# Pacing of the indirect row scatters issued from the GpSimd queue in the routing phase

A Trainium2 kernel in raw Bass, reviewed for correctness before it was run.

## The reference

~~~python
import numpy as np
import jax
import jax.numpy as jnp
def _softmax(x, axis=-1):
    return jax.nn.softmax(x, axis=axis)
def _gelu(x):
    return jax.nn.gelu(x, approximate=True)
def _silu(x):
    return jax.nn.silu(x)
def _sigmoid(x):
    return jax.nn.sigmoid(x)
def _layernorm(x, axis=-1, eps=1e-05):
    m = jnp.mean(x, axis=axis, keepdims=True)
    v = jnp.var(x, axis=axis, keepdims=True)
    return (x - m) / jnp.sqrt(v + eps)
def _scatter_add(tgt, idx, src, axis=0):
    return tgt.at[idx].add(src)
def _segment_sum(src, seg, n):
    return jax.ops.segment_sum(src, seg, n)
kernel_name = 'mk_sandwich_d1_jaxref_r8_afa092'
def setup_inputs(seed: int=0):
    np.random.seed(seed)
    _w = jnp.asarray
    def _L0_attn_setup():
        import jax, jax.numpy as jnp
        import numpy as np
        B, S, E, H = (4, 512, 128, 16)
        D = E // H
        def _phi(x):
            return jax.nn.elu(x) + 1.0
        key = jax.random.key(seed)
        k1, k2, k3 = jax.random.split(key, 3)
        x = jax.random.normal(k1, (B, S, E), dtype=jnp.float32)
        W_qkv = jax.random.normal(k2, (E, 3 * E), dtype=jnp.float32) * E ** (-0.5)
        b_qkv = jnp.zeros((3 * E,), dtype=jnp.float32)
        W_proj = jax.random.normal(k3, (E, E), dtype=jnp.float32) * E ** (-0.5)
        b_proj = jnp.zeros((E,), dtype=jnp.float32)
        return {'x': x, 'W_qkv': W_qkv, 'b_qkv': b_qkv, 'W_proj': W_proj, 'b_proj': b_proj}
    _L0_attn_in = _L0_attn_setup()
    def _L0_ffn_setup():
        import jax, jax.numpy as jnp
        import numpy as np
        EPS = 1e-05
        LN_EPS = 1e-05
        NUM_EXPERTS = 8
        TOP_K = 2
        HIDDEN = 128
        INTER = 256
        def _swiglu(x, wg, wu, wd):
            return jax.nn.silu(x @ wg) * (x @ wu) @ wd
        key = jax.random.key(seed)
        ks = jax.random.split(key, 10)
        B, S, H, I, E = (8, 512, HIDDEN, INTER, NUM_EXPERTS)
        std_h = 1.0 / np.sqrt(H)
        std_i = 1.0 / np.sqrt(I)
        return {'x': jax.random.normal(ks[0], (B, S, H), dtype=jnp.float32), 'ln_scale': jnp.ones((H,), dtype=jnp.float32), 'ln_bias': jnp.zeros((H,), dtype=jnp.float32), 'gate_w': jax.random.normal(ks[1], (E, H), dtype=jnp.float32) * 0.01, 'Wg': jax.random.normal(ks[2], (E, H, I), dtype=jnp.float32) * std_h, 'Wu': jax.random.normal(ks[3], (E, H, I), dtype=jnp.float32) * std_h, 'Wd': jax.random.normal(ks[4], (E, I, H), dtype=jnp.float32) * std_i, 'sWg': jax.random.normal(ks[5], (H, I), dtype=jnp.float32) * std_h, 'sWu': jax.random.normal(ks[6], (H, I), dtype=jnp.float32) * std_h, 'sWd': jax.random.normal(ks[7], (I, H), dtype=jnp.float32) * std_i}
    _L0_ffn_in = _L0_ffn_setup()
    _d = {'L0_attn_x': _L0_attn_in['x'], 'L0_attn_W_qkv': _L0_attn_in['W_qkv'], 'L0_attn_b_qkv': _L0_attn_in['b_qkv'], 'L0_attn_W_proj': _L0_attn_in['W_proj'], 'L0_attn_b_proj': _L0_attn_in['b_proj'], 'L0_ffn_ln_scale': _L0_ffn_in['ln_scale'], 'L0_ffn_ln_bias': _L0_ffn_in['ln_bias'], 'L0_ffn_gate_w': _L0_ffn_in['gate_w'], 'L0_ffn_Wg': _L0_ffn_in['Wg'], 'L0_ffn_Wu': _L0_ffn_in['Wu'], 'L0_ffn_Wd': _L0_ffn_in['Wd'], 'L0_ffn_sWg': _L0_ffn_in['sWg'], 'L0_ffn_sWu': _L0_ffn_in['sWu'], 'L0_ffn_sWd': _L0_ffn_in['sWd']}
    _x0 = _d['L0_attn_x']
    _d['L0_attn_x'] = jax.random.normal(jax.random.fold_in(jax.random.key(seed), 1), (8, 1024, 128), dtype=_x0.dtype)
    del _x0
    return _d
def reference(L0_attn_x, L0_attn_W_qkv, L0_attn_b_qkv, L0_attn_W_proj, L0_attn_b_proj, L0_ffn_ln_scale, L0_ffn_ln_bias, L0_ffn_gate_w, L0_ffn_Wg, L0_ffn_Wu, L0_ffn_Wd, L0_ffn_sWg, L0_ffn_sWu, L0_ffn_sWd):
    def _L0_attn_ref(x, W_qkv, b_qkv, W_proj, b_proj):
        import jax, jax.numpy as jnp
        import numpy as np
        B, S, E, H = (4, 512, 128, 16)
        D = E // H
        def _phi(x):
            return jax.nn.elu(x) + 1.0
        b, s, _ = x.shape
        qkv = (x @ W_qkv + b_qkv).reshape(b, s, 3, H, D)
        q, k, v = (qkv[:, :, 0], qkv[:, :, 1], qkv[:, :, 2])
        pq, pk = (_phi(q), _phi(k))
        kv = jnp.einsum('bshd,bshm->bhmd', pk, v)
        z = 1.0 / (jnp.einsum('bshd,bhd->bsh', pq, pk.sum(axis=1)) + 1e-06)
        attn = jnp.einsum('bshd,bhmd,bsh->bshm', pq, kv, z)
        attn = attn.reshape(b, s, H * D)
        _proj = attn @ W_proj + b_proj
        return attn
    def _L0_ffn_ref(x, ln_scale, ln_bias, gate_w, Wg, Wu, Wd, sWg, sWu, sWd):
        import jax, jax.numpy as jnp
        import numpy as np
        EPS = 1e-05
        LN_EPS = 1e-05
        NUM_EXPERTS = 8
        TOP_K = 2
        HIDDEN = 128
        INTER = 256
        def _swiglu(x, wg, wu, wd):
            return jax.nn.silu(x @ wg) * (x @ wu) @ wd
        B, S, H = x.shape
        xf = x.reshape(-1, H)
        mu = jnp.mean(xf, axis=-1, keepdims=True)
        var = jnp.var(xf, axis=-1, keepdims=True)
        xn = (xf - mu) * jax.lax.rsqrt(var + LN_EPS) * ln_scale + ln_bias
        logits = xn @ gate_w.T
        probs = jax.nn.softmax(logits, axis=-1)
        tk_probs, tk_idx = jax.lax.top_k(probs, TOP_K)
        tk_probs = tk_probs / (jnp.sum(tk_probs, axis=-1, keepdims=True) + EPS)
        onehot = tk_idx[..., None] == jnp.arange(NUM_EXPERTS)[None, None, :]
        w = jnp.sum(tk_probs[..., None] * onehot.astype(tk_probs.dtype), axis=1)
        out = _swiglu(xf, sWg, sWu, sWd)
        for e in range(NUM_EXPERTS):
            out = out + w[:, e:e + 1] * _swiglu(xf, Wg[e], Wu[e], Wd[e])
        return out.reshape(B, S, H)
    x = L0_attn_x
    x = x + _layernorm(_L0_attn_ref(_layernorm(x, axis=-1), L0_attn_W_qkv, L0_attn_b_qkv, L0_attn_W_proj, L0_attn_b_proj), axis=-1)
    x = x + _layernorm(_L0_ffn_ref(_layernorm(x, axis=-1), L0_ffn_ln_scale, L0_ffn_ln_bias, L0_ffn_gate_w, L0_ffn_Wg, L0_ffn_Wu, L0_ffn_Wd, L0_ffn_sWg, L0_ffn_sWu, L0_ffn_sWd), axis=-1)
    return x
_drawn_inputs = setup_inputs
def setup_inputs(seed=0):
    import zlib
    import numpy as np
    out = dict(_drawn_inputs(seed))
    spreads = {'L0_attn_b_qkv': (0.0, 0.1),
     'L0_attn_b_proj': (0.0, 0.1),
     'L0_ffn_ln_scale': (1.0, 0.2),
     'L0_ffn_ln_bias': (0.0, 0.1)}
    factors = {}
    for name, (base, spread) in spreads.items():
        noise = np.random.default_rng([zlib.crc32(name.encode()), seed]).standard_normal(out[name].shape)
        drawn = base * np.exp(spread * noise) if base else spread * noise
        out[name] = jnp.asarray(drawn.astype(out[name].dtype))
    for name, factor in factors.items():
        out[name] = (out[name] * factor).astype(out[name].dtype)
    return out
~~~

## The kernel before

This version passed the check below.

Parts that the change does not touch are left out, as marked.

~~~python
import concourse.bass as bass
from concourse import mybir
from contextlib import ExitStack
P = 128
E = 128
B, S = 8, 1024
NT = S // P
HEADS, D = 16, 8
INTER = 256
IC = INTER // P
NE = 8
TOK = B * S
CAP = TOK + P
ROW = E + 4
UNITS = 2 * TOK // P + NE
SLOTS = NE * CAP + NE * P
PADS = 2 * (NE * P + NE * P)
C_AHEAD = 3
C_ADD_AT = (11, 12)
POOL_ADDS = 6
C_GROUPS = ((0, 2, 8), (2, 2, 8), (4, 2, 8), (6, 1, 5), (7, 1, 5))
QU = 8
GROUPS = UNITS // QU
HALF = QU // 2
LN_EPS = 1e-5
EPS = 1e-5
SHIFT = 17
XNORM_AT = (12, 13, 14, 15, 16, 17, 18, 19, 24, 25, 26, 27, 28, 29, 30, 31, 32, 33, 34, 35, 36, 37, 38, 39, 40, 41, 42, 43, 44, 45, 46, 47, 48)
PHI_AT = (21, 23, 27, 30, 33, 35, 39)
WEIGHTS_AT = (23, 25, 28, 29, 33, 34, 36)
ROUTER_AT = (36, 43, 44, 45, 46, 47, 49, 50, 51, 52, 53, 54, 55, 56, 57, 58, 59, 60, 61, 62, 63, 65, 66, 67, 68, 69, 70, 71, 72, 73, 74)
PRODUCTS_AT = (50, 59, 74, 81)
SLOTS_AT = (75, 76, 77, 80)
XN_DVE = 1
RANK_AT = 4
SETUP_AT = (17, 22, 23, 24, 25, 26, 27, 28, 29, 30, 31, 32)
FIRST_XNORM = 3
STAGES = 7
LATE = 2
LATE_EARLY = 3
LATE_EARLY_AT = (23, 33)
COUNT_AT = 5
TABLE_AT = 4
PACK_AT = 5
XNT_AT = 6
Q_AT = 6
XN_AT = 5
DVE_PAIR = 252
KEEP = 2 * NT * E + NT
def program(nc, x, w_qkv, b_qkv, w_proj, b_proj, ln_scale, ln_bias, gate_w, wg, wu, wd, swg, swu, swd, out):
    f32, f32r, bf16, i32 = mybir.dt.float32, mybir.dt.float32r, mybir.dt.bfloat16, mybir.dt.int32
    ALU, ACT, AX = mybir.AluOpType, mybir.ActivationFunctionType, mybir.AxisListType
    ds = bass.ds
    x_v = x.rearrange("b (p t) f -> b p (t f)", t=NT)
    out_v = out.rearrange("b (p t) f -> b p (t f)", t=NT)
    slots_dram = nc.dram_tensor("slots_dram", (SLOTS, ROW), f32, kind="Internal").ap()
    routed_dram = nc.dram_tensor("routed_dram", (2 * TOK + PADS, E), f32, kind="Internal").ap()
    routed_v = routed_dram[0:2 * TOK, :].rearrange("(b p t) f -> b p (t f)", b=B, p=P)
    ctx = ExitStack()
    with ctx:
        def sb(name, shape, dt=f32):
            return ctx.enter_context(nc.sbuf_tensor(name, shape, dt))
        def pb(name):
            return ctx.enter_context(nc.psum_tensor(name, [P, 512], f32))
        def sem(name):
            return ctx.enter_context(nc.semaphore(name))
        wqkv = sb("wqkv", [P, 3 * E])
        wgu = [sb("wgu_hi", [P, NE, 2 * INTER], f32r), sb("wgu_lo", [P, NE, 2 * INTER], f32r)]
        wdn = sb("wdn", [P, NE, IC * E])
        swgu = sb("swgu", [P, 2 * INTER])
        swdn = sb("swdn", [P, IC * E])
        ident = sb("ident", [P, P])
        ones = sb("ones", [P, P])
        ones_bf = sb("ones_bf", [P, 512], bf16)
        tri = sb("tri", [P, P], bf16)
        head_mask = sb("head_mask", [P, HEADS])
        bias3 = sb("bias3", [P, 3 * E])
        bias_bf = sb("bias_bf", [P, 3 * E], bf16)
        bias_part = sb("bias_part", [P, 3 * E], bf16)
        bias_acc = sb("bias_acc", [P, 3 * E])
        gate_t = sb("gate_t", [P, NE])
        gate_s = sb("gate_s", [P, NE])
        gate_c = sb("gate_c", [P, NE])
        gate_b = sb("gate_b", [P, NE])
        ln_sc = sb("ln_sc", [P, 1])
        ln_bi = sb("ln_bi", [P, 1])
        ln_bi_w = sb("ln_bi_w", [P, P])
        minus1 = sb("minus1", [P, 1])
        rank_of = sb("rank_of", [P, NE])
        region = sb("region", [P, NE])
        tok2 = sb("tok2", [P, B * NT])
        powers = sb("powers", [P, QU])
        lower8 = sb("lower8", [P, NE, NE])
        unit_no = sb("unit_no", [P, UNITS])
        pad_rows = sb("pad_rows", [P, NE, ROW])
        keep = sb("keep", [P, B, KEEP])
        gu_stage = keep[:, B - 2:B, 0:NE // 2 * 2 * INTER]
        u_row = [sb(f"u_row{i}", [P, NT, ROW]) for i in range(2)]
        slot_i = [sb(f"slot_i{i}", [P, 2 * NT], i32) for i in range(2)]
        spare_rows = u_row[1]
        xn = sb("xn", [P, NT, E])
        xnT = sb("xnT", [P, S])
        q_e = sb("q_e", [P, 2, 512])
        k_e = sb("k_e", [P, 2, 2, E])
        pqT = sb("pqT", [P, S])
        pk = sb("pk", [P, NT, E])
        v1 = sb("v1", [P, NT, E + 1])
        kvm = sb("kvm", [P, E + HEADS])
        att = sb("att", [P, NT, E])
        zt = sb("zt", [P, 2, 2, HEADS])
        zr = sb("zr", [P, 2, 2, HEADS])
        nb_u = sb("nb_u", [P, NT])
        nb_x = sb("nb_x", [P, NT])
        uT = sb("uT", [P, S])
        st_a = sb("st_a", [P, NT, 6])
        st_1 = sb("st_1", [P, NT, 6])
        mv_a = sb("mv_a", [P, NT, 2])
        mv_u = sb("mv_u", [P, NT, 2])
        mv_1 = sb("mv_1", [P, NT, 2])
        ve = sb("ve", [P, 2 * NT])
        nt_ = sb("nt_", [P, 2 * NT])
        r_u = sb("r_u", [P, NT])
        r_ax = sb("r_ax", [P, 2 * NT])
        r_4 = sb("r_4", [P, NT])
        ve_u = sb("ve_u", [P, NT])
        ve_4 = sb("ve_4", [P, NT])
        nt_u = sb("nt_u", [P, NT])
        nt_4 = sb("nt_4", [P, NT])
        lg = sb("lg", [P, NT, NE])
        lg2 = sb("lg2", [P, NT, NE])
        cand = sb("cand", [P, NT, NE])
        oh1 = sb("oh1", [P, NT, NE])
        oh2 = sb("oh2", [P, NT, NE])
        oh_bf = sb("oh_bf", [P, NT, NE], bf16)
        total = sb("total", [P, NE])
        total_new = sb("total_new", [P, NE])
        total_bf = sb("total_bf", [P, NE], bf16)
        m1 = sb("m1", [P, NT])
        m2 = sb("m2", [P, NT])
        i1 = sb("i1", [P, NT])
        i2 = sb("i2", [P, NT])
        r_in = sb("r_in", [P, NT, NE + 1])
        r_exp = sb("r_exp", [P, NT, NE + 1])
        esum = sb("esum", [P, NT])
        den = sb("den", [P, NT])
        wden = sb("wden", [P, NT])
        pos = sb("pos", [P, NT, NE])
        slot_f = sb("slot_f", [P, 2 * NT])
        act_s = sb("act_s", [P, 2, 512])
        hid_s = sb("hid_s", [P, 2, 2, 512])
        act_g = sb("act_g", [P, 2, INTER])
        hid = sb("hid", [P, 2, INTER])
        hidT = sb("hidT", [P, 2, INTER])
        xb = u_row[0]
        yb = att
        xbT = [sb("xbT_hi", [P, 2, P], f32r), sb("xbT_lo", [P, 2, P], f32r)]
        yi = sb("yi", [P, QU], i32)
        other = sb("other", [P, QU])
        yw = sb("yw", [P, QU])
        cnt = sb("cnt", [P, NE])
        tl_i = sb("tl_i", [P, NE], i32)
        tl_s = sb("tl_s", [P, NE], i32)
        tl = sb("tl", [P, NE])
        tl8 = sb("tl8", [P, NE, NE])
        cum = sb("cum", [P, NE])
        gain = sb("gain", [P, NE])
        past = sb("past", [P, UNITS, NE])
        pk_sum = sb("pk_sum", [P, UNITS])
        pk_i = sb("pk_i", [P, UNITS], i32)
        unit_row = sb("unit_row", [P, UNITS], i32)
        unit_e = sb("unit_e", [P, 2 + UNITS])
        own_terms = sb("own_terms", [P, GROUPS, QU])
        own_f = sb("own_f", [P, GROUPS])
        own_i = sb("own_i", [P, GROUPS], i32)
        before_i = sb("before_i", [P, GROUPS], i32)
        unit_pack = sb("unit_pack", [P, GROUPS], i32)
        unit_ef = sb("unit_ef", [P, UNITS])
        unit_w = sb("unit_w", [P, UNITS], i32)
        pad_f = sb("pad_f", [P, NE])
        pad_i = sb("pad_i", [P, NE], i32)
        shift = sb("shift", [P, 2, 2 * NT])
        st_c = sb("st_c", [P, 2 * NT, 6])
        mv_c = sb("mv_c", [P, 2 * NT, 2])
        r_c = sb("r_c", [P, 2, 2 * NT])
        bank_t = [pb("bank_t0"), pb("bank_t1")]
        bank_p = [pb("bank_p0"), pb("bank_p1")]
        bank_g = [pb("bank_g0"), pb("bank_g1")]
        bank_h = [pb("bank_h0"), pb("bank_h1")]
        ring = [bank_g[0], bank_h[0], bank_g[1], bank_h[1]]
        w_loaded, sw_loaded, ew_loaded = sem("w_loaded"), sem("sw_loaded"), sem("ew_loaded")
        x_loaded = [sem("x_loaded0"), sem("x_loaded1")]
        consts = sem("consts")
        spare_in = sem("spare_in")
        setup = sem("setup")
        setup_ps = sem("setup_ps")
        attn_ps, xnT_ps, q_ps, kv_ps, sum_ps = sem("attn_ps"), sem("xnT_ps"), sem("q_ps"), sem("kv_ps"), sem("sum_ps")
        uT_ps, logit_ps, rank_ps = sem("uT_ps"), sem("logit_ps"), sem("rank_ps")
        gu_ps, ht_ps, y_ps, xbT_ps = sem("gu_ps"), sem("ht_ps"), sem("y_ps"), sem("xbT_ps")
        cnt_ps = sem("cnt_ps")
        sgate_ps, sup_ps, sy_ps = sem("sgate_ps"), sem("sup_ps"), sem("sy_ps")
        xnT_sb, q_exp, kv_exp, uT_sb, r_done = sem("xnT_sb"), sem("q_exp"), sem("kv_exp"), sem("uT_sb"), sem("r_done")
        xbT_hi = sem("xbT_hi")
        ssilu, sy_sb = sem("ssilu"), sem("sy_sb")
        silu, ht_sb, y_sb = sem("silu"), sem("ht_sb"), sem("y_sb")
        y_normed = sem("y_normed")
        pool_added = sem("pool_added")
        u_norm, x_norm = sem("u_norm"), sem("x_norm")
        u_dve, u_act, xn_dve, xn_act = sem("u_dve"), sem("u_act"), sem("xn_dve"), sem("xn_act")
        logit_read, rank_read = sem("logit_read"), sem("rank_read")
        dve = sem("dve")
        sp_passed = sem("sp_passed")
        dve_passed, pool_passed = sem("dve_passed"), sem("pool_passed")
        att_sb, pq_sb, pk_sb, kvm_sb = sem("att_sb"), sem("pq_sb"), sem("pk_sb"), sem("kvm_sb")
        x1_done = sem("x1_done")
        r_ready, oh_ready, slots_ready, rc_ready = sem("r_ready"), sem("oh_ready"), sem("slots_ready"), sem("rc_ready")
        hid_sb, xbT_lo, yi_sb = sem("hid_sb"), sem("xbT_lo"), sem("yi_sb")
        w_split = sem("w_split")
        shid_sb = sem("shid_sb")
        pads_ready, table_ready = sem("pads_ready"), sem("table_ready")
        res_ready = sem("res_ready")
        scattered = [sem("scattered0"), sem("scattered1")]
        pads_in = sem("pads_in")
        xb_in = [sem("xb_in0"), sem("xb_in1")]
        y_out = [sem("y_out0"), sem("y_out1")]
        stored = sem("stored")
        y0_in, y1_in = [sem(f"y0_in{b}") for b in range(B)], [sem(f"y1_in{b}") for b in range(B)]
        def of(b, n, k=0):
            return b * n + k
        def is_int(b):
            return isinstance(b, int)
        def late(b):
            return is_int(b) and b >= B - LATE
        def uT_at(b):
            return xnT if is_int(b) and b == B - 1 else uT
        def kept(b, a, z):
            return keep[:, ds(b, 1), a:z].rearrange("p b n -> p (b n)")
        def schedule(eng, step):
            for s in range(3):
                step(s, s % 2)
            with eng.Fori(0, (B - 4) // 2) as j:
                step(j * 2 + 3, 1)
                step(j * 2 + 4, 0)
            for s in range(B - 1, B + 2):
                step(s, s % 2)
        def has(b):
            return not is_int(b) or 0 <= b < B
        block = ctx.enter_context(nc.Block())
        @block.sync
        def _(sp):
            def load_x(b):
                if b >= 2:
                    sp.wait_ge(x_loaded[b % 2], 16 * (b // 2))
                sp.dma_start(kept(b, 0, NT * E), x_v[b, :, :]).then_inc(x_loaded[b % 2], 16)
            load_x(0)
            sp.dma_start(wqkv[:, :], w_qkv).then_inc(w_loaded, 16)
            for i in range(3):
                sp.dma_start(bias3[i:i + 1, :], b_qkv.rearrange("(a n) -> a n", a=1)).then_inc(w_loaded, 16)
            sp.dma_start(gate_t[:, :], gate_w.rearrange("e f -> f e"), allow_slow_non_contiguous=True).then_inc(w_loaded, 16)
            sp.dma_start(ln_sc[:, :], ln_scale.rearrange("(f a) -> f a", a=1)).then_inc(w_loaded, 16)
            sp.dma_start(ln_bi[:, :], ln_bias.rearrange("(f a) -> f a", a=1)).then_inc(w_loaded, 16)
            load_x(1)
            sp.dma_start(swgu[:, 0:INTER], swg).then_inc(sw_loaded, 16)
            sp.dma_start(swgu[:, INTER:2 * INTER], swu).then_inc(sw_loaded, 16)
            sp.dma_start(swdn[:, :].rearrange("p (c n) -> p c n", c=IC), swd.rearrange("(c p) n -> p c n", p=P)).then_inc(sw_loaded, 16)
            for h in range(2):
                e = slice(h * NE // 2, (h + 1) * NE // 2)
                stage = gu_stage[:, h, :].rearrange("p (e n) -> p e n", e=NE // 2)
                sp.dma_start(stage[:, :, 0:INTER], wg[e, :, :].rearrange("e p n -> p e n")).then_inc(ew_loaded, 16)
                sp.dma_start(stage[:, :, INTER:2 * INTER], wu[e, :, :].rearrange("e p n -> p e n")).then_inc(ew_loaded, 16)
            for e in range(NE):
                sp.dma_start(wdn[:, e, :].rearrange("p (c n) -> p c n", c=IC), wd[e, :, :].rearrange("(c p) n -> p c n", p=P)).then_inc(ew_loaded, 16)
            sp.wait_ge(consts, 1)
            sp.dma_start(slots_dram[NE * CAP:SLOTS, :].rearrange("(p e) n -> p (e n)", p=P),
                         spare_rows[:, :, :].rearrange("p e n -> p (e n)")).then_inc(spare_in, 16)
            for b in range(2, B):
                if b == B - 2:
                    sp.wait_ge(w_split, 4)
                load_x(b)
            sp.wait_ge(pads_ready, 1)
            for e in range(NE):
                row = sp.value_load(pad_i[0:1, e:e + 1], min_val=0, max_val=NE * CAP - P)
                sp.dma_start(slots_dram[ds(row, P), :], pad_rows[:, e, :]).then_inc(pads_in, 16)
            sp.wait_ge(table_ready, 1)
            sp.wait_ge(pads_in, 16 * NE)
            sp.wait_ge(spare_in, 16)
            for i in range(2):
                sp.wait_ge(scattered[i], 16 * 2 * NT * (B // 2))
            def load_unit(n, i):
                row = sp.value_load(unit_row[0:1, ds(n, 1)], min_val=0, max_val=SLOTS - P)
                sp.dma_start(xb[:, i, :], slots_dram[ds(row, P), :]).then_inc(xb_in[i // HALF], 16)
            for i in range(QU):
                load_unit(i, i)
            with sp.Fori(1, GROUPS) as j:
                for i in range(QU):
                    if i % HALF == 0:
                        sp.wait_ge(yi_sb, of(j, 2, i // HALF - 1))
                        sp.sem_inc(sp_passed, 1)
                    sp.wait_ge(xbT_ps, of(j, QU, i - QU + 1))
                    load_unit(j * QU + i, i)
            for b in range(B):
                if b < POOL_ADDS:
                    sp.wait_ge(pool_added, b + 1)
                else:
                    sp.wait_ge(res_ready, b - POOL_ADDS + 1)
                sp.dma_start(out_v[b, :, :], kept(b, 0, NT * E)).then_inc(stored, 16)
            sp.wait_ge(stored, 16 * B)
        @block.gpsimd
        def _(pool):
            g = nc.gpsimd
            n = [0]
            def link(ins):
                n[0] += 1
                ins.then_inc(setup, 1)
            link(g.memset(ident[:, :], 0.0))
            link(g.memset(ones[:, :], 1.0))
            link(g.memset(ones_bf[:, :], 1.0))
            link(g.memset(tri[:, :], 1.0))
            link(g.memset(head_mask[:, :], 1.0))
            link(g.memset(lower8[:, :, :], 1.0))
            link(g.memset(spare_rows[:, :, :], 0.0))
            link(g.memset(pad_rows[:, :, :], 0.0))
            link(g.memset(v1[:, :, E:E + 1], 1.0))
            link(g.memset(total[:, :], 0.0))
            link(g.memset(total_bf[:, :], 0.0))
            link(g.iota(rank_of[:, :], [[-1, NE]], base=NE, channel_multiplier=0, allow_small_or_imprecise_dtypes=True))
            for e in range(NE):
                link(g.memset(region[:, e:e + 1], float(e * CAP)))
            for i in range(QU):
                link(g.memset(powers[:, i:i + 1], float(NE ** i)))
            link(g.memset(unit_e[:, 0:2], 0.0))
            link(g.iota(tok2[:, :].rearrange("p (b t) -> p b t", b=B), [[2 * S, B], [2, NT]], base=0, channel_multiplier=2 * NT, allow_small_or_imprecise_dtypes=True))
            link(g.iota(unit_no[:, :], [[1, UNITS]], base=0, channel_multiplier=0, allow_small_or_imprecise_dtypes=True))
            pool.wait_ge(setup, n[0])
            link(g.affine_select(out=ident[:, :], in_=ident[:, :], compare_op=ALU.not_equal, fill=1.0, base=0, pattern=[[-1, P]], channel_multiplier=1))
            link(g.affine_select(out=tri[:, :], in_=tri[:, :], compare_op=ALU.is_gt, fill=0.0, base=0, pattern=[[1, P]], channel_multiplier=-1))
            link(g.affine_select(out=lower8[:, :, :], in_=lower8[:, :, :], compare_op=ALU.is_ge, fill=0.0, base=0, pattern=[[1, NE], [-1, NE]], channel_multiplier=0))
            link(g.affine_select(out=head_mask[:, :], in_=head_mask[:, :], compare_op=ALU.is_ge, fill=0.0, base=0, pattern=[[-D, HEADS]], channel_multiplier=1))
            link(g.iota(pad_rows[:, :, E:E + 1], [[2 * P, NE], [0, 1]], base=2 * TOK, channel_multiplier=2, allow_small_or_imprecise_dtypes=True))
            link(g.iota(spare_rows[:, :, E:E + 1], [[2, NE], [0, 1]], base=2 * TOK + 2 * NE * P, channel_multiplier=2 * NE, allow_small_or_imprecise_dtypes=True))
            pool.wait_ge(setup, n[0])
            g.affine_select(out=head_mask[:, :], in_=head_mask[:, :], compare_op=ALU.is_ge, fill=0.0, base=D - 1, pattern=[[D, HEADS]], channel_multiplier=-1).then_inc(consts, 1)
            pool.wait_ge(ew_loaded, 16 * (4 + NE))
            halves = [(gu_stage[:, h, :], [w[:, h * NE // 2:(h + 1) * NE // 2, :].rearrange("p e n -> p (e n)") for w in wgu]) for h in range(2)]
            for stage, (hi, _) in halves:
                g.tensor_copy(hi, stage).then_inc(w_split, 1)
            pool.wait_ge(w_split, 2)
            for stage, (hi, lo) in halves:
                g.tensor_tensor(lo, stage, hi.bitcast(f32), ALU.subtract).then_inc(w_split, 1)
            def scatter(k, par):
                pool.wait_ge(slots_ready, of(k, 1, 1))
                pool.sem_inc(pool_passed, 1)
                for t in range(NT):
                    for c in range(2):
                        g.indirect_dma_start(slots_dram, bass.IndirectOffsetOnAxis(ap=slot_i[par][:, c * NT + t:c * NT + t + 1], axis=0),
                                             u_row[par][:, t, :], None).then_inc(scattered[par], 16)
            with pool.Fori(0, B // 2) as j:
                scatter(j * 2, 0)
                scatter(j * 2 + 1, 1)
            def scatter_y(n_, i, half):
                pool.wait_ge(y_sb, n_ + 1)
                pool.wait_ge(yi_sb, half)
                pool.sem_inc(pool_passed, 1)
                g.indirect_dma_start(routed_dram, bass.IndirectOffsetOnAxis(ap=yi[:, i:i + 1], axis=0), yb[:, i, :], None).then_inc(y_out[i // HALF], 16)
            with pool.Fori(0, GROUPS) as j:
                for i in range(QU):
                    scatter_y(j * QU + i, i, j * 2 + (i // HALF + 1))
            for i in range(2):
                pool.wait_ge(y_out[i], 16 * HALF * (GROUPS))
            def add_rows(b, c, in_):
                pool.dma_start(kept(b, NT * E, 2 * NT * E).rearrange("p (t n) -> p t n", n=E), routed_v[b, :, :].rearrange("p (t c n) -> p t c n", c=2, n=E)[:, :, c, :],
                               accum_op=ALU.add).then_inc(in_[b], 16)
            for b in range(C_AHEAD):
                add_rows(b, 0, y0_in)
            for b in range(B):
                pool.wait_ge(y0_in[b], 16)
                add_rows(b, 1, y1_in)
                if b + C_AHEAD < B:
                    add_rows(b + C_AHEAD, 0, y0_in)
            for b in range(POOL_ADDS):
                pool.wait_ge(y_normed, b + 1)
                g.tensor_tensor(kept(b, 0, NT * E), kept(b, 0, NT * E), kept(b, NT * E, 2 * NT * E), ALU.add).then_inc(pool_added, 1)
        @block.tensor
        def _(pe):
            mm = nc.tensor.matmul
            pe.wait_ge(consts, 1)
            pe.wait_ge(setup_ps, 1)
            mm(bank_h[0][:, 0:NE], ones[:, :], gate_s[:, :], start=True, stop=True)
            mm(bank_h[0][:, NE:2 * NE], ln_bi_w[:, :], gate_t[:, :], start=True, stop=True).then_inc(setup_ps, 1)
            def attn(k, uses):
                pe.wait_ge(kvm_sb, of(k, 1, 1))
                pe.wait_ge(pq_sb, of(k, 2, 2))
                for i in uses:
                    if i < 2:
                        pe.wait_ge(pk_sb, of(k, 4, 4))
                    else:
                        pe.wait_ge(att_sb, of(k, 4, i - 1))
                    for h in range(2):
                        t = 2 * i + h
                        last = mm(bank_p[i % 2][:, 256 * h:256 * h + E + HEADS], pqT[:, t * P:(t + 1) * P], kvm[:, :], start=True, stop=True)
                    last.then_inc(attn_ps, 1)
            def transpose_xn(f):
                pe.wait_ge(xn_dve, of(f, 1, 1))
                pe.wait_ge(xn_act, of(f, 1, 1))
                for i in range(2):
                    if has(f - 2):
                        if i == 0:
                            pe.wait_ge(uT_sb, of(f, 2, -2))
                        else:
                            pe.wait_ge(rank_read, f - 1)
                    elif has(f - 1):
                        if i == 0:
                            pe.wait_ge(kvm_sb, f)
                        else:
                            pe.wait_ge(xnT_sb, 2 * f)
                    for t in range(4 * i, 4 * i + 4):
                        last = nc.tensor.transpose(bank_t[i][:, (t % 4) * P:(t % 4 + 1) * P], xn[:, t, :], ident[:, :])
                    last.then_inc(xnT_ps, 1)
            def queries(f):
                for i in range(2):
                    pe.wait_ge(xnT_sb, of(f, 2, i + 1))
                    if not is_int(f) or f > 0:
                        pe.wait_ge(att_sb, of(f, 4, i - 1))
                    mm(bank_p[i][:, :], bias_bf[:, 0:E], ones_bf[:, :], start=True, stop=False)
                    mm(bank_p[i][:, :], wqkv[:, 0:E], xnT[:, i * 512:(i + 1) * 512], start=False, stop=True).then_inc(q_ps, 1)
            def keys_values(f):
                for i in range(4):
                    if i < 2:
                        pe.wait_ge(pq_sb, of(f, 2, i + 1))
                    else:
                        pe.wait_ge(pk_sb, of(f, 4, i - 1))
                    for h in range(2):
                        t = 2 * i + h
                        o = bank_p[i % 2][:, 256 * h:256 * h + 256]
                        mm(o, ones_bf[:, 0:P], bias_bf[:, E:3 * E], start=True, stop=False)
                        last = mm(o, xnT[:, t * P:(t + 1) * P], wqkv[:, E:3 * E], start=False, stop=True)
                    last.then_inc(kv_ps, 1)
                for t in range(NT):
                    if t % 2 == 0:
                        pe.wait_ge(pk_sb, of(f, 4, t // 2 + 1))
                    last = mm(bank_t[0][:, 0:E + 1], pk[:, t, :], v1[:, t, :], start=t == 0, stop=t == NT - 1)
                last.then_inc(sum_ps, 1)
            def shared(m, par, stage):
                half = 1 if stage in (3, 5, 6) else 0
                H = m * 2 + half
                k = par * 2 + half
                first = is_int(m) and m == 0 and half == 0
                def gate_up(c, which):
                    bank = ring[(k + 2 * c + which) % 4]
                    last = mm(bank[:, :], swgu[:, which * INTER + c * P:which * INTER + (c + 1) * P], uT_at(m)[:, half * 512:(half + 1) * 512], start=True, stop=True)
                    last.then_inc(sup_ps if which else sgate_ps, 1)
                if stage in (0, 3):
                    pe.wait_ge(uT_sb, of(m, 2, half + 1))
                    if half:
                        pe.wait_ge(shid_sb, of(m, 4, 1))
                    gate_up(0, 0)
                if stage in (1, 3):
                    if half:
                        pe.wait_ge(ssilu, of(m, 4, 2))
                    gate_up(0, 1)
                if stage in (2, 5):
                    gate_up(1, 0)
                    if not first:
                        pe.wait_ge(sy_sb, of(m, 2, half))
                    gate_up(1, 1)
                if stage in (4, 6):
                    pe.wait_ge(shid_sb, of(m, 4, 2 * half + 2))
                    for t in range(4):
                        for c in range(IC):
                            last = mm(ring[k % 4][:, t * P:(t + 1) * P], hid_s[:, half, c, t * P:(t + 1) * P], swdn[:, c * E:(c + 1) * E], start=c == 0, stop=c == IC - 1)
                    last.then_inc(sy_ps, 1)
            def transpose_u(k, par, uses):
                for i in uses:
                    pe.wait_ge(u_act if i else u_dve, of(k, 1, 1))
                    if i == 1 and has(k + 1):
                        pe.wait_ge(kvm_sb, of(k, 1, 2))
                    for t in range(4 * i, 4 * i + 4):
                        last = nc.tensor.transpose(bank_t[1 - i][:, (t % 4) * P:(t % 4 + 1) * P], u_row[par][:, t, 0:E], ident[:, :])
                    last.then_inc(uT_ps, 1)
            def logits(k):
                for t in range(NT):
                    if t % 4 == 0:
                        pe.wait_ge(uT_sb, of(k, 2, t // 4 + 1))
                    last = mm(bank_t[1][:, t * NE:(t + 1) * NE], uT_at(k)[:, t * P:(t + 1) * P], gate_c[:, :], start=True, stop=True)
                last.then_inc(logit_ps, 1)
            def ranks(m):
                pe.wait_ge(oh_ready, of(m, 1, 1))
                o = bank_t[1]
                oh = oh_bf[:, :, :].rearrange("p t e -> p (t e)")
                mm(o[:, 64:128], tri[:, :], oh, start=True, stop=False)
                for s in range(1, NT):
                    mm(o[:, 64 + s * NE:128], ones_bf[:, 0:P], oh[:, 0:(NT - s) * NE], start=False, stop=False)
                mm(o[:, 64:128], ones_bf[:, 0:P], total_bf[:, :].unsqueeze(1).to_broadcast([P, NT, NE]), start=False, stop=True).then_inc(rank_ps, 1)
            def step(s, par):
                m = s - 1
                if has(s):
                    keys_values(s)
                if is_int(s) and s == B:
                    late_stages(0, LATE_EARLY)
                if has(m):
                    transpose_u(m, 1 - par, range(1))
                if has(s):
                    attn(s, range(2))
                own = has(m) and not late(m)
                for stage in range(STAGES):
                    if own:
                        shared(m, 1 - par, stage)
                    if stage < 2 and has(s):
                        attn(s, range(stage + 2, stage + 3))
                    if stage == 1 and has(m):
                        transpose_u(m, 1 - par, range(1, 2))
                        logits(m)
                    if has(m) and stage == RANK_AT:
                        ranks(m)
                    if has(s + 1) and stage == XNT_AT:
                        transpose_xn(s + 1)
                    if has(s + 1) and stage == Q_AT:
                        queries(s + 1)
            def late_stages(a, z):
                for i in range(a, z):
                    shared(B - LATE + i // STAGES, (B - LATE + i // STAGES) % 2, i % STAGES)
                    if i == COUNT_AT:
                        pe.wait_ge(oh_ready, B + 1)
                        mm(bank_t[0][:, 0:NE], ones_bf[:, 0:P], total_bf[:, :], start=True, stop=True).then_inc(cnt_ps, 1)
            pe.wait_ge(setup_ps, 3)
            pe.wait_ge(w_loaded, 16 * 7)
            pe.wait_ge(sw_loaded, 16 * 3)
            transpose_xn(0)
            queries(0)
            schedule(pe, step)
            late_stages(LATE_EARLY, LATE * STAGES)
            pe.wait_ge(sy_sb, 2 * B)
            pe.wait_ge(w_split, 4)
            pe.wait_ge(table_ready, 1)
            pack_reg = pe.alloc_register("pack")
            def load_pack(j):
                pe.reg_load(pack_reg, unit_pack[0:1, ds(j, 1)])
            def group_experts():
                at = {i: 3 * (i if i >= 0 else QU + 2 + i) for i in range(-2, QU)}
                number = pe.snap(pack_reg, min_val=0, max_val=(1 << 3 * (QU + 2)) - 1)
                return {i: ((number >> at[i]) & (NE - 1)).with_bounds(min_val=0, max_val=NE - 1) for i in at}
            def transpose_x(j, i):
                if i % HALF == 0:
                    pe.wait_ge(xb_in[i % QU // HALF], (j + i // QU) * 16 * HALF + 16 * HALF)
                nc.tensor.transpose(bank_t[i % 2][:, 0:E], xb[:, i % QU, 0:E], ident[:, :]).then_inc(xbT_ps, 1)
            def hid_t(n_, i):
                pe.wait_ge(hid_sb, n_ + 1)
                for c in range(IC):
                    last = nc.tensor.transpose(bank_h[i][:, c * P:(c + 1) * P], hid[:, i, c * P:(c + 1) * P], ident[:, :])
                last.then_inc(ht_ps, 1)
            def down(n_, i, e):
                pe.wait_ge(ht_sb, n_ + 1)
                for c in range(IC):
                    last = mm(bank_h[i][:, INTER:INTER + E], hidT[:, i, c * P:(c + 1) * P], wdn[:, ds(e, 1), c * E:(c + 1) * E].rearrange("p e n -> p (e n)"),
                              start=c == 0, stop=c == IC - 1)
# ... lines 555 to 574 left out
            NJ = GROUPS
# ... lines 576 to 583 left out
        def _(act):
            A = nc.scalar.activation
# ... lines 586 to 691 left out
            J = GROUPS - 1
# ... lines 693 to 709 left out
        def _(dv):
# ... lines 711 to 821 left out
            def residual(k, par):
# ... lines 823 to 837 left out
                if not is_int(k) or k >= 2:
                    dv.wait_ge(scattered[par], (k - par) * (8 * 2 * NT))
                v.scalar_tensor_tensor(out=nb_u[:, :], in0=mv_u[:, :, 0], scalar=-1.0, in1=r_u[:, :], op0=ALU.mult, op1=ALU.mult).then_inc(u_norm, 1)
                yield
# ... lines 842 to 1089 left out
            LOOPS = (B - 4) // 2
# ... lines 1091 to 1188 left out
_INS = ['L0_attn_x', 'L0_attn_W_qkv', 'L0_attn_b_qkv', 'L0_attn_W_proj', 'L0_attn_b_proj', 'L0_ffn_ln_scale',
        'L0_ffn_ln_bias', 'L0_ffn_gate_w', 'L0_ffn_Wg', 'L0_ffn_Wu', 'L0_ffn_Wd', 'L0_ffn_sWg', 'L0_ffn_sWu', 'L0_ffn_sWd']
def kernel(**inputs):
# ... lines 1192 to 1197 left out
    for name in _INS:
        a = _np.ascontiguousarray(inputs[name])
        arrays[f"in_{name}"] = a
        args.append(nc.dram_tensor(f"in_{name}", a.shape, _mybir.dt.from_np(a.dtype), kind="ExternalInput").ap())
    args.append(nc.dram_tensor("out_dram", (B, S, E), _mybir.dt.float32, kind="ExternalOutput").ap())
# ... lines 1203 to 1206 left out
~~~

## The change

Each call of `scatter` sends sixteen indirect DMAs that place the rows of one batch into `slots_dram`. The change bounds how many of them are outstanding: from the fourth DMA of a batch onward, GpSimd first waits on the batch's own completion semaphore, so that no more than `IN_FLIGHT = 3` are in flight. The threshold is the count left by earlier batches of the same parity plus sixteen for each DMA that must be complete. Addresses, data and the final totals stay as they were.

~~~diff
--- before.py
+++ after.py
@@ -24,8 +24,9 @@
 HALF = QU // 2
 LN_EPS = 1e-5
 EPS = 1e-5
 SHIFT = 17
+IN_FLIGHT = 3
 XNORM_AT = (12, 13, 14, 15, 16, 17, 18, 19, 24, 25, 26, 27, 28, 29, 30, 31, 32, 33, 34, 35, 36, 37, 38, 39, 40, 41, 42, 43, 44, 45, 46, 47, 48)
 PHI_AT = (21, 23, 27, 30, 33, 35, 39)
 WEIGHTS_AT = (23, 25, 28, 29, 33, 34, 36)
 ROUTER_AT = (36, 43, 44, 45, 46, 47, 49, 50, 51, 52, 53, 54, 55, 56, 57, 58, 59, 60, 61, 62, 63, 65, 66, 67, 68, 69, 70, 71, 72, 73, 74)
@@ -350,8 +351,10 @@
                 pool.wait_ge(slots_ready, of(k, 1, 1))
                 pool.sem_inc(pool_passed, 1)
                 for t in range(NT):
                     for c in range(2):
+                        if 2 * t + c >= IN_FLIGHT:
+                            pool.wait_ge(scattered[par], (k - par) * (8 * 2 * NT) + 16 * (2 * t + c - IN_FLIGHT + 1))
                         g.indirect_dma_start(slots_dram, bass.IndirectOffsetOnAxis(ap=slot_i[par][:, c * NT + t:c * NT + t + 1], axis=0),
                                              u_row[par][:, t, :], None).then_inc(scattered[par], 16)
             with pool.Fori(0, B // 2) as j:
                 scatter(j * 2, 0)
~~~

## The check

The check is the build for the chip, then a run in the instruction-level simulator with its race detector on. The run must end, and the outputs must be finite and agree with the reference within bounds. The ways it can end:

A. it passes
B. a data race: two accesses to the same memory (SBUF, PSUM or DRAM) that nothing orders, a PSUM bank conflict among them
C. a semaphore race: a wait that different increments can meet, or an increment or clear that is not ordered with a wait and can change what the wait sees
D. deadlock or hang: instructions wait on each other for ever, whether the build finds the cycle, the simulator stops, or the run times out
E. NaN or inf turns up in an output or on the way
F. wrong values: finite, but they differ from the reference by more than the check allows
G. a read of memory that was never written or still holds another tile's data, or an access out of bounds
H. the build refuses the kernel: no space, an operand or instruction that the hardware rules do not allow, or a check of the builder such as low-precision accumulation
I. the chip stops the program with an error

## The review, before the run

Only the `scatter` loop on GpSimd changes. No tile, address, dtype or arithmetic on data is touched, so the risk lies in semaphore counts and their ordering.

**Counts.** One call issues `NT * 2 = 16` DMAs of 16 increments each, 256 per call. For parity 0, k = 2j; for parity 1, k = 2j + 1. In both cases `(k - par) * (8 * 2 * NT)` is 2j * 128 = 256j, which is exactly what earlier calls of that parity leave. With n = 2t + c, the wait asks for 256j + 16(n - 2). At n = 3 it is 256j + 16, and at n = 15 it is 256j + 208. The base and the step are right.

**Deadlock.** Before the wait at n, n DMAs of this call have been issued and only n - 2 are demanded. DMA completion needs nothing more from GpSimd, so each wait is eventually met. `pool_passed` is incremented before the loop, as before. Safe.

**Trip boundary.** The first three DMAs of a call have no new wait. For k >= 2, DVE's `dv.wait_ge(scattered[par], (k - par) * (8 * 2 * NT))` runs before it refills that parity's buffers. The earlier call has therefore fully landed, and the base 256j is exact. Safe.

**Final count.** SP's `sp.wait_ge(scattered[i], 16 * 2 * NT * (B // 2))` asks for 1024. Four calls of 256 still give 1024. Safe.

**Data.** `u_row[par]` and `slot_i[par]` are still released by the full-count wait on DVE. The new waits add ordering and remove none. No new read, write or index appears, so out-of-bounds access, NaN and wrong values have no new source.

**Build.** Register-valued waits already exist on this engine (`of(k, 1, 1)` inside the same `Fori`). Twenty-six more per loop body look acceptable.

**What the new wait can be met by.** Take j = 0, par = 0, n = 3. DMAs 0, 1 and 2 have been issued, all with `.then_inc(scattered[par], 16)`, so 48 increments are outstanding. The wait is `scattered[0] >= 16`.

Nothing makes those 16 come from DMA 0. The Trainium skill's DMA page says a DMA's increment of 16 is sixteen separate engine completions. It adds that two DMAs in flight on one semaphore can fill each other's count. Six increments from DMA 0, five from DMA 1 and five from DMA 2 meet the wait with no DMA complete.

The same holds at every n from 3 to 15. The demand is 16(n - 2) above the base while 16n may already have been posted. The increments of the two newest DMAs are not ordered with the wait, and sharing one GpSimd queue does not order completions.

No data depends on these waits, so the values would still come out right. The race detector, however, judges the semaphore itself.

**How the old code treats this.** It avoids such partial waits throughout:
- `load_x` waits for the previous DMA on `x_loaded[b % 2]` before it issues another.
- `pool.wait_ge(ew_loaded, 16 * (4 + NE))` waits for all twelve loads, although the split needs only the first four.
- `y0_in` and `y1_in` are one semaphore per batch.
- `xb_in` and `y_out` are split by half, and the waits visible on them ask for whole sets.
- `pool.sem_inc(pool_passed, 1)` follows a passed wait, though no wait on `pool_passed` is visible.

The new line is the only visible DMA wait asking for less than everything issued on its semaphore. Pacing of this kind can be had with a separate semaphore per in-flight slot, for example three used in rotation.

**Least trust:** `pool.wait_ge(scattered[par], ... + 16 * (2 * t + c - IN_FLIGHT + 1))`. It passes only if the detector treats DMAs of one GpSimd queue as completing in order.

Chances: A 0.19, B 0.04, C 0.70, D 0.02, E 0.005, F 0.01, G 0.005, H 0.02, I 0.01.

Forecast: C

## The result

The version failed with a semaphore race.

~~~text
SemaphoreRace: Pool (I-611) waits for semaphore $167 scattered0 >= 16, which can be met by Pool (I-598) (incremented it to 16) and also by Pool (I-604) (incremented it to 48): on hardware the wait may pass after either.
~~~

## The repair

A later version passed the same check. Against the failing version:

~~~diff
--- before.py
+++ after.py
@@ -19,19 +19,19 @@
 C_ADD_AT = (11, 12)
 POOL_ADDS = 6
 C_GROUPS = ((0, 2, 8), (2, 2, 8), (4, 2, 8), (6, 1, 5), (7, 1, 5))
 QU = 8
 GROUPS = UNITS // QU
 HALF = QU // 2
 LN_EPS = 1e-5
 EPS = 1e-5
 SHIFT = 17
-IN_FLIGHT = 3
+LANES = 4
 XNORM_AT = (12, 13, 14, 15, 16, 17, 18, 19, 24, 25, 26, 27, 28, 29, 30, 31, 32, 33, 34, 35, 36, 37, 38, 39, 40, 41, 42, 43, 44, 45, 46, 47, 48)
 PHI_AT = (21, 23, 27, 30, 33, 35, 39)
 WEIGHTS_AT = (23, 25, 28, 29, 33, 34, 36)
 ROUTER_AT = (36, 43, 44, 45, 46, 47, 49, 50, 51, 52, 53, 54, 55, 56, 57, 58, 59, 60, 61, 62, 63, 65, 66, 67, 68, 69, 70, 71, 72, 73, 74)
 PRODUCTS_AT = (50, 59, 74, 81)
 SLOTS_AT = (75, 76, 77, 80)
 XN_DVE = 1
 RANK_AT = 4
 SETUP_AT = (17, 22, 23, 24, 25, 26, 27, 28, 29, 30, 31, 32)
@@ -213,19 +213,19 @@
         dve_passed, pool_passed = sem("dve_passed"), sem("pool_passed")
         att_sb, pq_sb, pk_sb, kvm_sb = sem("att_sb"), sem("pq_sb"), sem("pk_sb"), sem("kvm_sb")
         x1_done = sem("x1_done")
         r_ready, oh_ready, slots_ready, rc_ready = sem("r_ready"), sem("oh_ready"), sem("slots_ready"), sem("rc_ready")
         hid_sb, xbT_lo, yi_sb = sem("hid_sb"), sem("xbT_lo"), sem("yi_sb")
         w_split = sem("w_split")
         shid_sb = sem("shid_sb")
         pads_ready, table_ready = sem("pads_ready"), sem("table_ready")
         res_ready = sem("res_ready")
-        scattered = [sem("scattered0"), sem("scattered1")]
+        lane_out = [sem(f"lane_out{i}") for i in range(LANES)]
         pads_in = sem("pads_in")
         xb_in = [sem("xb_in0"), sem("xb_in1")]
         y_out = [sem("y_out0"), sem("y_out1")]
         stored = sem("stored")
         y0_in, y1_in = [sem(f"y0_in{b}") for b in range(B)], [sem(f"y1_in{b}") for b in range(B)]
         def of(b, n, k=0):
             return b * n + k
         def is_int(b):
             return isinstance(b, int)
@@ -278,20 +278,20 @@
                     sp.wait_ge(w_split, 4)
                 load_x(b)
             sp.wait_ge(pads_ready, 1)
             for e in range(NE):
                 row = sp.value_load(pad_i[0:1, e:e + 1], min_val=0, max_val=NE * CAP - P)
                 sp.dma_start(slots_dram[ds(row, P), :], pad_rows[:, e, :]).then_inc(pads_in, 16)
             sp.wait_ge(table_ready, 1)
             sp.wait_ge(pads_in, 16 * NE)
             sp.wait_ge(spare_in, 16)
-            for i in range(2):
-                sp.wait_ge(scattered[i], 16 * 2 * NT * (B // 2))
+            for lane in lane_out:
+                sp.wait_ge(lane, 16 * (2 * NT // LANES) * B)
             def load_unit(n, i):
                 row = sp.value_load(unit_row[0:1, ds(n, 1)], min_val=0, max_val=SLOTS - P)
                 sp.dma_start(xb[:, i, :], slots_dram[ds(row, P), :]).then_inc(xb_in[i // HALF], 16)
             for i in range(QU):
                 load_unit(i, i)
             with sp.Fori(1, GROUPS) as j:
                 for i in range(QU):
                     if i % HALF == 0:
                         sp.wait_ge(yi_sb, of(j, 2, i // HALF - 1))
@@ -346,23 +346,27 @@
                 g.tensor_copy(hi, stage).then_inc(w_split, 1)
             pool.wait_ge(w_split, 2)
             for stage, (hi, lo) in halves:
                 g.tensor_tensor(lo, stage, hi.bitcast(f32), ALU.subtract).then_inc(w_split, 1)
             def scatter(k, par):
                 pool.wait_ge(slots_ready, of(k, 1, 1))
                 pool.sem_inc(pool_passed, 1)
                 for t in range(NT):
                     for c in range(2):
-                        if 2 * t + c >= IN_FLIGHT:
-                            pool.wait_ge(scattered[par], (k - par) * (8 * 2 * NT) + 16 * (2 * t + c - IN_FLIGHT + 1))
+                        i = 2 * t + c
+                        if not (is_int(k) and k == 0 and i < LANES):
+                            pool.wait_ge(lane_out[i % LANES], k * 16 * (2 * NT // LANES) + 16 * (i // LANES))
+                            pool.sem_inc(pool_passed, 1)
                         g.indirect_dma_start(slots_dram, bass.IndirectOffsetOnAxis(ap=slot_i[par][:, c * NT + t:c * NT + t + 1], axis=0),
-                                             u_row[par][:, t, :], None).then_inc(scattered[par], 16)
-            with pool.Fori(0, B // 2) as j:
+                                             u_row[par][:, t, :], None).then_inc(lane_out[i % LANES], 16)
+            scatter(0, 0)
+            scatter(1, 1)
+            with pool.Fori(1, B // 2) as j:
                 scatter(j * 2, 0)
                 scatter(j * 2 + 1, 1)
             def scatter_y(n_, i, half):
                 pool.wait_ge(y_sb, n_ + 1)
                 pool.wait_ge(yi_sb, half)
                 pool.sem_inc(pool_passed, 1)
                 g.indirect_dma_start(routed_dram, bass.IndirectOffsetOnAxis(ap=yi[:, i:i + 1], axis=0), yb[:, i, :], None).then_inc(y_out[i // HALF], 16)
             with pool.Fori(0, GROUPS) as j:
                 for i in range(QU):
@@ -833,19 +837,21 @@
                 yield
                 dv.wait_ge(x1_done, of(k, 1, 1))
                 dv.sem_inc(dve_passed, 1)
                 yield from stats(lambda t: x1[:, t, :], st_a, mv_u, ve_u[:, :])
                 yield from rsqrt(r_u[:, :], ve_u[:, :], nt_u[:, :])
                 if is_int(k) and k == 1:
                     dv.wait_ge(spare_in, 16)
                     dv.wait_ge(w_split, 4)
                 if not is_int(k) or k >= 2:
-                    dv.wait_ge(scattered[par], (k - par) * (8 * 2 * NT))
+                    for lane in lane_out:
+                        dv.wait_ge(lane, (k - 1) * (16 * 2 * NT // LANES))
+                    dv.sem_inc(dve_passed, 1)
                 v.scalar_tensor_tensor(out=nb_u[:, :], in0=mv_u[:, :, 0], scalar=-1.0, in1=r_u[:, :], op0=ALU.mult, op1=ALU.mult).then_inc(u_norm, 1)
                 yield
                 for t in range(NT // 2):
                     last = v.tensor_scalar(u_row[par][:, t, 0:E], x1[:, t, :], mv_u[:, t, 0:1], r_u[:, t:t + 1], ALU.subtract, ALU.mult)
                     if t < NT // 2 - 1:
                         yield
                 last.then_inc(u_dve, 1)
                 yield
             def att_norm(f):
~~~

## Why

**The fault.** The failing line is the new wait in `scatter`: `pool.wait_ge(scattered[par], (k - par) * (8 * 2 * NT) + 16 * (2 * t + c - IN_FLIGHT + 1))`. It shares its semaphore with every DMA of the call, because each one ends in `.then_inc(scattered[par], 16)`.

Let n = 2t + c. The wait appears from n = 3. At that point n DMAs of the call have been issued on `scattered[par]`, and the wait asks for only n - 2 of them. Two more completions than demanded may already have been posted.

The message can be placed by its threshold. `scattered0 >= 16` arises only in the even-batch call with k = 0 at n = 3, since (0 - 0) * 128 + 16 * (3 - 3 + 1) = 16. The other Pool thresholds on that semaphore are larger. DVE asks for multiples of 256, and SP asks for 1024.

At that wait the DMAs n = 0, 1 and 2 are out, each owing 16 increments. In the simulated run I-598 took the count to 16 and I-604 took it to 48, which fits n = 0 and n = 2. Nothing orders those completions. If the DMA that posted last in that run had landed first, it would have met the wait alone. That is what the tool states. The same arithmetic holds for n = 4 to 15 and for the odd batches, but the run stopped at the first case.

The totals were right: 256 per call and 1024 at the end. No data depended on the partial waits. DVE's full-count wait guards `u_row[par]`, and SP's guards the reads of `slots_dram`. The fault lies in what the wait is able to prove.

**The repair.** Four semaphores, `lane_out`, replace the two. DMA i of a call uses `lane_out[i % LANES]`. Before it is issued, Pool waits for `k * 16 * (2 * NT // LANES) + 16 * (i // LANES)`, that is 64k + 16(i // 4). Earlier calls leave 64k on a lane, and i // 4 earlier DMAs of this call used it. The wait therefore asks for everything ever issued on that lane. One DMA per lane is outstanding, so only one increment can meet each threshold. This is a cure, and it really bounds the number in flight, at four instead of three.

The lanes are shared by both parities, so the other two waits had to change with them:
- SP asks for `16 * (2 * NT // LANES) * B` = 512 on each lane.
- DVE asks for `(k - 1) * (16 * 2 * NT // LANES)` = 64(k - 1), which is calls 0 to k - 2. Call k - 1 cannot meet it early, because its first DMA on a lane is issued only after Pool has seen 64(k - 1) there.

Peeling `scatter(0, 0)` and `scatter(1, 1)` lets k be the integer 0, so that the first use of each lane skips a wait for zero. It does not remove the race. Nor does dropping `IN_FLIGHT`.

**Not settled.** Whether the added `pool.sem_inc(pool_passed, 1)` and `dv.sem_inc(dve_passed, 1)` were needed for the pass is not shown; no run separates them. Why the message names these two DMAs and not the one between them is also open. Removing the new wait returns to the version that passed earlier, without a bound inside a batch.

## On a chip

The wait could pass on a chip before DMA 0 had landed, because the Trainium skill's DMA page says that two DMAs in flight on one semaphore can fill each other's count; if the sixteen increments come from several unfinished DMAs, the limit of three in flight would then not hold. By the code shown no value would come out wrong, since the buffers and `slots_dram` are guarded by full-count waits. Whether exceeding the limit does other harm on a chip is not shown.

## The review in hindsight

The review was right. The deciding step was to compare what the wait demands with what has been issued: "The demand is 16(n - 2) above the base while 16n may already have been posted." It had first checked that base, step and totals were correct, and it did not take that as proof that the wait identifies DMA 0. It picked the case j = 0, par = 0, n = 3, threshold 16, which is the one in the message.

Its worked example mixes six, five and five single increments from three DMAs. The tool's account is simpler: a later DMA's whole increment meets the wait. The cause is the same.

It left one doubt open, whether the detector treats DMAs of one GpSimd queue as completing in order. The message shows that it does not.

Its suggested remedy, three semaphores in rotation, points the right way but leaves a detail out. Sixteen DMAs do not divide by three, so a rotation restarted each call would give the lanes six, five and five. The repair's four lanes give each the same 64 per call.

## What to carry to other kernels

When a change adds a wait on a DMA semaphore, compare the threshold with all increments that may have been issued on that semaphore at that point. If the threshold is lower and no earlier wait separates those DMAs, the wait does not say which DMA finished, even with one issuing queue and correct totals. To bound the number of DMAs in flight, give each slot its own semaphore and wait for that slot's full count before using it again. When the semaphores are regrouped, recount every other wait on them.
